# A change to a kernel

A Trainium2 kernel in raw Bass. Each change is traced through the code before it is run; then its result is given, and at the end why.

## The inputs

The reference program's inputs, by name, type and shape:

~~~text
L0_attn_x: float32 [8, 512, 128]
L0_attn_params: float32 [16, 36]
L0_attn_Wv: float32 [128, 128]
L0_attn_bv: float32 [128]
L0_attn_Wo: float32 [128, 128]
L0_attn_bo: float32 [128]
L0_ffn_ln1_w: float32 [2, 128]
L0_ffn_ln1_b: float32 [2, 128]
L0_ffn_ln2_w: float32 [2, 128]
L0_ffn_ln2_b: float32 [2, 128]
L0_ffn_wq: float32 [2, 128, 128]
L0_ffn_wk: float32 [2, 128, 128]
L0_ffn_wv: float32 [2, 128, 128]
L0_ffn_wo: float32 [2, 128, 128]
L0_ffn_bq: float32 [2, 128]
L0_ffn_bk: float32 [2, 128]
L0_ffn_bv: float32 [2, 128]
L0_ffn_bo: float32 [2, 128]
L0_ffn_gate_w: float32 [2, 128, 8]
L0_ffn_gate_b: float32 [2, 8]
L0_ffn_e_w1: float32 [2, 8, 128, 512]
L0_ffn_e_b1: float32 [2, 8, 512]
L0_ffn_e_w2: float32 [2, 8, 512, 128]
L0_ffn_e_b2: float32 [2, 8, 128]
L0_c: float32 [8, 128]
L0_wmod: float32 [128, 768]
~~~

## The kernel

This version passes the check below. Parts that the changes do not touch are left out, as marked.

~~~python
from contextlib import ExitStack
import concourse.bass as bass
from concourse import mybir
F32 = mybir.dt.float32
BF16 = mybir.dt.bfloat16
U32 = mybir.dt.uint32
I32 = mybir.dt.int32
ALU = mybir.AluOpType
ACT = mybir.ActivationFunctionType
AX_X = mybir.AxisListType.X
P = 128
EPS = 1e-5
NEG = -1e30
E_CONST = 2.718281828459045
class Phase:
    def __init__(self, s, first_batch, causal, own_k, stream, wq, wk, wv, bq, bk, bv, hw, hb, n):
        self.s, self.first_batch, self.causal, self.own_k, self.stream = s, first_batch, causal, own_k, stream
        self.wq, self.wk, self.wv, self.bq, self.bk, self.bv = wq, wk, wv, bq, bk, bv
# ... lines 19 to 23 left out
def adaln_block(nc, x_in, params, Wv, bv, Wo, bo, ln1_w, ln1_b, ln2_w, ln2_b, wq, wk, wv, wo, bq, bk, bv2, bo2,
                gate_w, gate_b, e_w1, e_b1, e_w2, e_b2, c_in, wmod, out):
    NB, S, D = x_in.shape
    H = params.shape[0]
    HD = D // H
    TC = S // P
    E = gate_w.shape[2]
    FF = e_w1.shape[3]
    FC = FF // P
    L = gate_w.shape[0]
    HG = 4
    G = H // HG
    PAIRS = H // 2
    STEPS = G * TC
    UNITS = STEPS * HG
    LAG = 8
    SCALE = float(HD) ** -0.5
    assert D == P and HD == 8 and NB == 8 and STEPS == 16 and E == 8 and L == 2
    Q_PARTS = (0, 0, 0, 1, 1, 2)
    K_PARTS = (0, 1, 2, 0, 1, 0)
# ... lines 44 to 50 stand in the diff
            return ctx.enter_context(nc.sbuf_tensor(name, shape, dt))
        def psum(name, shape=(P, 512), dt=F32):
            return ctx.enter_context(nc.psum_tensor(name, list(shape), dt))
        def sem(name):
            return ctx.enter_context(nc.semaphore(name))
        xr = sb("xr", [P, NB * S])
        yr = sb("yr", [P, NB * S])
        ident = sb("ident", [P, P])
        identb = sb("identb", [P, P], BF16)
        mask_q = sb("mask_q", [P, S])
        head_sel = sb("head_sel", [P, 36])
        ones8 = sb("ones8", [E, P])
        blockdiag = sb("blockdiag", [P, H])
        iota8 = sb("iota8", [P, E])
        minus_half = sb("minus_half", [P, NB * TC])
        e_const = sb("e_const", [P, TC])
# ... lines 67 to 72 stand in the diff
        gate_sb = sb("gate_sb", [P, L, E])
        wq_sb = sb("wq_sb", [P, L, P])
        wk_sb = sb("wk_sb", [P, L, P])
        wv_sb = sb("wv_sb", [P, L, P])
        wo_sb = sb("wo_sb", [P, L, P])
        w_outer = sb("w_outer", [P, 2, P])
        wo_gated = sb("wo_gated", [P, P])
        tril_rows = sb("tril_rows", [P, HD])
        tril_block = sb("tril_block", [P, P])
        w1_sb = sb("w1_sb", [P, E, FF])
# ... lines 83 to 87 left out
        condT = sb("condT", [P, NB])
        mod_cols = sb("mod_cols", [P, 2, NB])
# ... lines 90 to 95 left out
        hT = sb("hT", [P, S])
        q_f = sb("q_f", [P, S])
        k_f = sb("k_f", [P, S])
        q_parts = sb("q_parts", [P, 3, S], BF16)
        k_parts = sb("k_parts", [P, 3, S], BF16)
        stacks = sb("stacks", [P, 6, PAIRS, S], BF16)
        Qs = [[stacks[:, 2 * n + a] for a in range(2)] for n in range(2)]
        Ks = [stacks[:, 4 + n] for n in range(2)]
        Vt = [sb(f"Vt{n}", [P, TC, H, 32]) for n in range(2)]
        CAUSAL_AT = [HG * sum(S - P * j for j in range(c)) for c in range(TC + 1)]
        work_all = sb("work", [P, CAUSAL_AT[TC]])
        work = work_all[:, 0:2 * HG * S].rearrange("p (n s) -> p n s", s=S)
        def probs(ph, step):
            c = step % TC
            if ph.causal:
                return work_all[:, CAUSAL_AT[c]:CAUSAL_AT[c + 1]].rearrange("p (h s) -> p h s", h=HG)
            return work[:, step % 2 * HG:(step % 2 + 1) * HG, :]
        flat = work_all
        wmod_sb = flat[:, 0:6 * P]
        w_raw = flat[:, 6 * P:8 * P].rearrange("p (n d) -> p n d", n=2)
        batch_row = flat[0:NB, 8 * P:16 * P].rearrange("p (b d) -> p b d", b=NB)
# ... lines 117 to 122 stand in the diff
        av_sb = [sb(f"av_sb{n}", [P, S]) for n in range(2)]
        recip = sb("recip", [P, TC, HG])
        y_sb = sb("y_sb", [P, TC, P])
        yT = sb("yT", [P, S])
        bias_gated = sb("bias_gated", [P, P])
        stats2 = sb("stats2", [P, TC, 6])
        mean_var2 = sb("mean_var2", [P, TC, 2])
        var_eps2 = sb("var_eps2", [P, TC])
        rstd2 = sb("rstd2", [P, TC])
        hid = [work[:, n * FC:(n + 1) * FC, :] for n in range(2)]
# ... lines 133 to 145 left out
        mv_all = sb("mv_all", [P, NB * TC, 2])
        ve_all = sb("ve_all", [P, NB * TC])
        rstd_all = sb("rstd_all", [P, NB * TC])
        hsum = sb("hsum", [P, NB])
        seq_both = sb("seq_both", [NB, 2, NB, 2])
        seqB = sb("seqB", [P, 2 * NB])
        seq_idx = sb("seq_idx", [P, 2 * NB], I32)
        NSLOT = 4
        w1_slot = [w1_sb[:, n, :] for n in range(NSLOT)]
        w2_slot = [w2_sb[:, n, :, :] for n in range(NSLOT)]
# ... lines 156 to 163 stand in the diff
        HB = banks[0:4]
# ... lines 165 to 172 stand in the diff
        s_x = sem("x_loaded")
        s_w = sem("expert_weights_loaded")
        s_pool0 = sem("pool_setup_chain")
        s_const = sem("constants_built")
        s_dve0 = sem("dve_setup_chain")
        s_pe0 = sem("pe_setup")
        s_act0 = sem("act_setup")
        s_own_pool = sem("pool_own")
        s_own_dve = sem("dve_own")
        s_own_sp = sem("sp_own")
        def attention_names(tag, more=()):
            names = ("stats_done", "rstd_chain", "xn_ready", "xT_ready", "hT_ready", "q_proj", "k_proj", "v_proj",
                     "qf_ready", "q_copied", "kf_ready", "k_copied", "q_split_chain", "k_split_chain", "q_split",
                     "k_split", "q_stacked", "k_stacked", "q_spilled", "k_spilled", "v_ready", "scores_q", "max_done", "max_T", "shift_half",
                     "shift_split", "shift_copied", "shift_rows0", "shift_rows1", "scores_k", "exp_done", "masked", "av_done", "av_copied", "heads_sel",
                     "recip_done", "y_ready", "yT_done", "yT_copied", "out_proj", "bias_added", "residual_done",
                     "mv_chain") + more
            return {n: sem(f"{tag}_{n}") for n in names}
        outer = Phase(attention_names("o", ("wo_gated", "bias_gated", "stats2_done", "tail_chain", "tail_normed",
                                                       "tail_scaled", "tail_done", "mv2_chain")), first_batch=0, causal=False, own_k=False, stream=xr,
                      wq=tril_block[:, :], wk=None, wv=w_outer[:, 0, :], bq=None, bk=None, bv=cols[:, BV:BV + 1],
                      hw=None, hb=None, n=None)
# ... lines 195 to 201 stand in the diff
            "gap_ready", "gap_exp", "gate_chain", "combine_ready", "combine_T", "combineT_copied", "b2_ready",
            "b2_added", "hidden", "gelu_done", "expert_out", "accumulated")}
        seq = {n: sem(f"s_{n}") for n in (
            "mv_chain", "aggregated", "rstd_chain", "rstd_ready", "xn_ready", "xT_ready", "hT_ready", "logits_ready", "gate_chain",
            "gap_ready", "gap_exp", "both_ready", "both_B", "picked", "loaded0", "loaded1", "loaded2", "loaded3", "hidden", "gelu_done", "expert_out",
            "b2_added", "accumulated", "gated", "added", "stored")}
        seq_loaded = [seq["loaded0"], seq["loaded1"], seq["loaded2"], seq["loaded3"]]
        SLOT_DMAS = 4
        def rows_shifted(ph, g):
            return (ph.s["shift_rows0"], ph.s["shift_rows1"])[g % 2]
        def tokens(stream, b, c=None):
            if c is None:
                return stream[:, bass.ds(b * S, S)].rearrange("p (c d) -> p c d", c=TC)
            return stream[:, bass.ds(b * S + c * P, P)]
        def batches(eng, ph, body):
            n = ph.first_batch
            body(n, 0, False, True, True)
            with eng.Fori(0, (NB - 2) // 2) as j:
                body(j * 2 + (n + 1), 1, True, True, True)
                body(j * 2 + (n + 2), 0, True, True, True)
            body(n + NB - 1, 1, True, True, False)
            body(n + NB, 0, True, False, False)
        def second_pass(i, q, prev, cur, k, lag):
            if k < lag:
# ... lines 226 to 232 stand in the diff
            return banks[first_banks(ph) + u % (5 - first_banks(ph))]
        def weigh_lag(ph):
            return LAG + 2 if ph.causal else LAG + 1
        def select_step(ph):
            return weigh_lag(ph) - LAG
        def first_width(ph, c):
            return (c + 1) * P if ph.causal else S
        def second_low(ph, c):
            return c * P if ph.causal else 0
        block = ctx.enter_context(nc.Block())
        @block.sync
        def _(sp):
            def load(dst, src, **kw):
                sp.dma_start(dst, src, **kw).then_inc(s_ld, 16)
            def load_x(b, s):
                sp.dma_start(xr[:, b * S:(b + 1) * S].rearrange("p (c d) -> p c d", c=TC),
                             x_in[b].rearrange("(c p) d -> p c d", p=P)).then_inc(s, 16)
            load_x(0, s_x0)
            load(cond[:, :], c_in)
            load(wmod_sb[:, :], wmod)
            load(w_raw[:, 0, :], Wv)
            load(w_raw[:, 1, :], Wo)
            sp.wait_ge(s_const, 1)
            for r in range(HD):
                load(tril_rows[r::HD, 0:r + 1],
                     params[:, r * (r + 1) // 2:r * (r + 1) // 2 + r + 1], allow_slow_non_contiguous=(r == 0))
            for n, v in enumerate((ln1_w, ln1_b, ln2_w, ln2_b, bq, bk)):
                load(rows[2 * n:2 * n + 2, :], v)
            load(rows[B1:BV, :], e_b1.rearrange("l e (f p) -> (l e f) p", p=P))
            load(rows[BV:BV + 1, :], bv.unsqueeze(0))
            load(rows[BV + 1:NROW, :], bv2)
            load(bias_row[:, 0, :], bo.partition_broadcast(P))
            for n in range(L):
# ... lines 266 to 273 stand in the diff
            for b in range(1, NB):
# ... lines 275 to 302 stand in the diff
                for n in range(HG):
                    sp.dma_start(Qs[q][n % 2][SHIFT_ROW:SHIFT_ROW + 2, 2 * g + n // 2, :], shift[g % 2][n::HG, :]).then_inc(rows_shifted(ph, g), 16)
            def attention(ph):
                n = ph.first_batch
                spill_q(ph, n)
                spill_k(ph, n)
                stack_q(ph, n, 0)
                stack_k(ph, n, 0)
                def body(i, q, prev, cur, nxt):
# ... lines 312 to 327 left out
                batches(sp, ph, body)
# ... lines 329 to 331 left out
            sp.wait_ge(seq["picked"], 1)
            def fill_slots(j):
                for slot in range(NSLOT):
                    n = j * NSLOT + slot
                    sp.sem_inc(s_own_sp, 1)
                    e = sp.value_load(seq_idx[0:1, bass.ds(n, 1)], min_val=0, max_val=E - 1)
                    wait(sp, seq["accumulated"], n - NSLOT + 1)
                    sp.wait_ge(seq["picked"], 1)
                    for dst, src in (
                        (w1_slot[slot], e_w1[1, bass.ds(e, 1), :, :].rearrange("o d f -> (o d) f")),
                        (w2_slot[slot], e_w2[1, bass.ds(e, 1), :, :].rearrange("o (f p) d -> p (o f) d", p=P)),
                        (b1_slot[slot][:, :], cols[:, bass.ds(e * FC + (B1 + E * FC), FC)]),
                        (b2_slot[slot], e_b2[1, bass.ds(e, 1), :].rearrange("o d -> (o d)").partition_broadcast(P)),
                    ):
                        sp.dma_start(dst, src).then_inc(seq_loaded[slot], 16)
            fill_slots(0)
            with sp.Fori(1, NB // 2) as j:
                fill_slots(j)
        @block.gpsimd
        def _(pool):
            chain = [0]
            def link(ins):
                chain[0] += 1
                ins.then_inc(s_pool0, 1)
                pool.wait_ge(s_pool0, chain[0])
            link(pool.memset(tril_rows[:, :], 0.0))
            pool.memset(ones8[:, :], 1.0).then_inc(s_const, 1)
            for t in (ident, identb, mask_q, head_sel, batch_row):
                link(pool.memset(t[:], 0.0))
            link(pool.memset(blockdiag[:, :], 1.0))
            def select(t, pattern, op, fill, base, mult):
                link(pool.affine_select(out=t, in_=t, compare_op=op, fill=fill, base=base, pattern=pattern,
                                        channel_multiplier=mult))
            select(ident[:, :], [[-1, P]], ALU.not_equal, 1.0, 0, 1)
            select(blockdiag[:, :], [[-HD, H]], ALU.is_ge, 0.0, 0, 1)
            select(blockdiag[:, :], [[HD, H]], ALU.is_ge, 0.0, HD - 1, -1)
            select(batch_row[:, :, :], [[-1, NB], [0, P]], ALU.not_equal, 1.0, 0, 1)
            select(identb[:, :], [[-1, P]], ALU.not_equal, 1.0, 0, 1)
            select(mask_q[:, S - P:S], [[-1, P]], ALU.is_ge, NEG, 0, 1)
            select(head_sel[:, 0:32].rearrange("p (j d) -> p j d", j=HG), [[-32, HG], [-1, HD]], ALU.not_equal, 1.0, 0, 1)
            select(head_sel[:, 32:36], [[-32, HG]], ALU.not_equal, 1.0, -HD, 1)
            link(pool.memset(minus_half[:, :], -0.5))
            link(pool.memset(e_const[:, :], E_CONST))
            link(pool.memset(wo_gated[:, :], 0.0))
# ... lines 376 to 379 left out
            pool.wait_ge(s_dve0, DVE_SETUP)
            def wait(eng, sem_, value):
# ... lines 382 to 386 left out
                eng.sem_inc(s_own_pool, 1)
            def normalise(piece, dst, src, mv, s_stats, s_chain, done, ve, rs, n):
                if piece == 0:
                    wait(pool, s_stats, n + 1)
                    pool.tensor_scalar(ve[:, :], mv[:, :, 1], EPS, None, ALU.add).then_inc(s_chain, 1)
                    wait(pool, s_chain, n * 3 + 1)
                    pool.tensor_tensor(rs[:, :], ve[:, :], minus_half[:, 0:TC], ALU.pow).then_inc(s_chain, 1)
                elif piece == 1:
                    pool.tensor_tensor(dst, src, mv[:, :, 0:1].to_broadcast([P, TC, P]), ALU.subtract).then_inc(s_chain, 1)
                else:
                    wait(pool, s_chain, n * 3 + 3)
                    pool.tensor_tensor(dst, dst, rs[:, :].unsqueeze(2).to_broadcast([P, TC, P]), ALU.mult).then_inc(done, 1)
            def split(piece, full, parts, s_full, s_high, s_chain, done, b):
                if piece == 0:
                    wait(pool, s_full, b + 1)
                    wait(pool, s_high, b + 1)
                    pool.tensor_tensor(full[:, :], full[:, :], parts[:, 0, :], ALU.subtract).then_inc(s_chain, 1)
                elif piece == 1:
                    wait(pool, s_chain, b * 2 + 1)
                    pool.tensor_scalar(parts[:, 1, :], full[:, :], 1.0, None, ALU.mult).then_inc(s_chain, 1)
                else:
                    wait(pool, s_chain, b * 2 + 2)
                    pool.tensor_tensor(parts[:, 2, :], full[:, :], parts[:, 1, :], ALU.subtract).then_inc(done, 1)
            def attention(ph):
# ... lines 411 to 416 left out
                def bias(b, q):
# ... lines 418 to 428 left out
                    pool.tensor_tensor(t, t, row.unsqueeze(1).to_broadcast([P, TC, P]), ALU.add).then_inc(s["bias_added"], 1)
# ... lines 430 to 433 left out
                def tail(b):
# ... lines 435 to 439 left out
                    pool.tensor_tensor(t, t, modB[:, bass.ds(b, 1), 2, :].to_broadcast([P, TC, P]), ALU.mult)\
                        .then_inc(s["tail_scaled"], 1)
                    wait(pool, s["tail_scaled"], b + 1)
                    pool.tensor_tensor(t, t, modB[:, bass.ds(b, 1), 1, :].to_broadcast([P, TC, P]), ALU.add)\
                        .then_inc(s["tail_done"], 1)
                def split_q(b, piece):
                    split(piece, q_f, q_parts, s["qf_ready"], s["q_copied"], s["q_split_chain"], s["q_split"], b)
                def split_k(b, piece):
                    split(piece, k_f, k_parts, s["kf_ready"], s["k_copied"], s["k_split_chain"], s["k_split"], b)
                def mask(b, step):
                    wait(pool, s["exp_done"], b * UNITS + (step + 1) * HG)
# ... lines 451 to 457 left out
                for piece in range(3 if ph.own_k else 0):
                    split_k(ph.first_batch, piece)
                def body(i, q, prev, cur, nxt):
                    for k in range(STEPS):
                        b, _, step, on = second_pass(i, q, prev, cur, k, LAG)
                        if on and ph.causal:
# ... lines 464 to 470 left out
                        if 8 <= k < 11 and nxt and ph.own_k:
# ... lines 472 to 498 left out
            pool.tensor_scalar(ve_all[:, :], mv_all[:, :, 1], EPS, None, ALU.add).then_inc(seq["rstd_chain"], 1)
# ... lines 500 to 503 left out
            def finish(b):
                wait(pool, seq["accumulated"], b * 2 + 2)
                t = tokens(yr, b)
                pool.tensor_tensor(t, t, modB[:, bass.ds(b, 1), 3, :].to_broadcast([P, TC, P]), ALU.mult)\
# ... lines 508 to 510 left out
                wait(pool, seq["stored"], b * 16)
                pool.tensor_tensor(o, t, tokens(xr, b), ALU.add).then_inc(seq["added"], 1)
                wait(pool, seq["added"], b + 1)
                pool.dma_start(out[bass.ds(b, 1), :, :].rearrange("o (c p) d -> p (o c) d", p=P), o).then_inc(seq["stored"], 16)
            finish(0)
            with pool.Fori(1, NB) as b:
                finish(b)
            wait(pool, seq["stored"], NB * 16)
        @block.scalar
        def _(act):
# ... lines 521 to 530 stand in the diff
                s = ph.s
                def copy_hT(b):
                    act.wait_ge(s["xT_ready"], b + 1)
                    wait(act, s["v_proj"], b)
                    if ph is outer:
                        sc = mod_cols[:, 1, bass.ds(b, 1)]
                        bi = mod_cols[:, 0, bass.ds(b, 1)]
                    else:
                        sc, bi = ph.hw, ph.hb
                    act.activation(hT[:, :], MB[:, :], ACT.Identity, bias=bi, scale=sc).then_inc(s["hT_ready"], 1)
                def copy_proj(b, bank, full, parts, bias, s_proj, s_full, s_high, s_split, done):
                    act.wait_ge(s_proj, b + 1)
                    wait(act, s_split, b)
                    for sem_, n in done:
# ... lines 545 to 548 left out
                    act.activation(parts[:, 0, :], bank[:, :], fn, **kw).then_inc(s_high, 1)
                def copy_q(b):
                    done = [(s["q_stacked"], 16 * STACK_DMAS)] + ([] if ph.own_k else [(s["k_stacked"], 16 * STACK_DMAS)])
                    copy_proj(b, MA, q_f, q_parts, ph.bq, s["q_proj"], s["qf_ready"], s["q_copied"], s["q_split"], done)
                def copy_k(b):
                    copy_proj(b, MB, k_f, k_parts, ph.bk, s["k_proj"], s["kf_ready"], s["k_copied"], s["k_split"],
                              [(s["k_stacked"], 16 * STACK_DMAS)])
                def exp(b, step, n):
                    u = step * HG + n
                    act.wait_ge(s["scores_k"], b * UNITS + u + 1)
                    wait(act, s["av_done"], b * STEPS + step + 1 - (TC if ph.causal else 2))
                    w = S - second_low(ph, step % TC)
# ... lines 561 to 565 left out
                def copy_v(b, q):
                    act.wait_ge(s["v_proj"], b + 1)
                    wait(act, s["av_done"], (b - 1) * STEPS)
                    act.activation(Vt[q][:, :, :, 0:HD].rearrange("p c h d -> p (c h) d"),
                                   MA[:, :].rearrange("p (n d) -> p n d", d=HD), ACT.Copy).then_inc(s["v_ready"], 1)
                def copy_yT(b):
                    act.wait_ge(s["yT_done"], b + 1)
                    act.activation(yT[:, :], MB[:, :], ACT.Identity, bias=ph.bv).then_inc(s["yT_copied"], 1)
                copy_hT(ph.first_batch)
                copy_q(ph.first_batch)
                if ph.own_k:
# ... lines 577 to 579 left out
                def body(i, q, prev, cur, nxt):
                    for k in range(STEPS):
# ... lines 582 to 592 left out
                        if k == 5 and nxt and ph.own_k:
# ... lines 594 to 603 left out
            def tok_hT(b):
                act.wait_ge(tok["xT_ready"], b + 1)
                wait(act, tok["hidden"], b * E * FC)
                act.activation(hT[:, :], MA[:, :], ACT.Identity, bias=cols[:, LN2B:LN2B + 1],
                               scale=cols[:, LN2W:LN2W + 1]).then_inc(tok["hT_ready"], 1)
            def tok_experts(b):
                for e in range(E):
                    for f in range(FC):
# ... lines 612 to 615 left out
                        act.activation(hid[e % 2][:, f, :], HB[f][:, :], ACT.Gelu,
                                       bias=cols[:, B1 + u:B1 + u + 1]).then_inc(tok["gelu_done"], 1)
# ... lines 618 to 627 left out
            for b in range(NB):
                act.wait_ge(seq["xT_ready"], b + 1)
                act.activation(hT_all[:, b * S:(b + 1) * S], (MA, MB)[b % 2][:, :], ACT.Identity, bias=cols[:, LN2B + 1:LN2B + 2],
                               scale=cols[:, LN2W + 1:LN2W + 2], accum_out=hsum[:, b:b + 1]).then_inc(seq["hT_ready"], 1)
# ... lines 632 to 637 left out
                        act.wait_ge(seq["hidden"], n * FC + f + 1)
                        act.activation(hid[slot % 2][:, f, :], HB[f][:, :], ACT.Gelu,
                                       bias=b1_slot[slot][:, f:f + 1]).then_inc(seq["gelu_done"], 1)
            seq_experts(0)
            with act.Fori(1, NB // 2) as j:
                seq_experts(j)
        @block.vector
        def _(dve):
            chain = [0]
            def link(ins):
# ... lines 648 to 653 stand in the diff
            for n in range(2):
                link(dve.memset(stacks[:, 2 * n:2 * n + 2], 0.0))
                link(dve.memset(Ks[n][:], 1.0))
            dve.wait_ge(s_ld, ALL_SMALL)
            dve.wait_ge(s_act0, 1)
            link(dve.tensor_scalar(cond_b[:, :], cond_a[:, :], 1.0, None, ALU.add))
            link(dve.reciprocal(cond_a[:, :], cond_b[:, :]))
# ... lines 661 to 678 stand in the diff
                link(dve.tensor_scalar(mod_tmp[:, n, :], src, 0.0, 2.0, ALU.is_ge, ALU.mult))
                link(dve.tensor_scalar(mod_tmp2[:, n, :], src, -1.0, None, ALU.mult))
                link(dve.scalar_tensor_tensor(mod_tmp2[:, n, :], src, 0.25, mod_tmp2[:, n, :], ALU.max, ALU.max))
                link(dve.scalar_tensor_tensor(mod_row[:, 3 * n, :], mod_tmp[:, n, :], 1.0, mod_tmp2[:, n, :],
                                              ALU.subtract, ALU.mult))
            link(dve.tensor_scalar(mod_row[:, 2, :], mod_row[:, 2, :], 1.0, None, ALU.add))
            assert chain[0] == DVE_MODROW
            dve.wait_ge(s_act0, 3 + NB)
            link(dve.memset(denom[:, :], 1.0))
            assert chain[0] == DVE_SETUP
            def settled(sem_, value):
                dve.wait_ge(sem_, value)
                dve.sem_inc(s_own_dve, 1)
            def statistics(stream, b, st, mv, s_chain, done, n):
                if not (isinstance(n, int) and n == 0):
                    settled(done, n)
                for c in range(TC):
                    ins = dve.bn_stats(st[:, c, :], tokens(stream, b, c))
                ins.then_inc(s_chain, 1)
                settled(s_chain, n + 1)
                for c in range(TC):
                    ins = dve.bn_aggr(mv[:, c, :], st[:, c, :])
                ins.then_inc(done, 1)
            def attention(ph):
                s = ph.s
                def stats_of(b):
                    if ph is outer:
                        if isinstance(b, int) and b == 0:
                            dve.wait_ge(s_x0, 16)
                        else:
                            dve.wait_ge(s_x, 16 * (NB - 1))
                    wait(dve, s["xn_ready"], b)
# ... lines 711 to 719 stand in the diff
                        dve.tensor_tensor_reduce(bank_q(ph, v)[:, 0:w], bank_q(ph, v)[:, 0:w], mask_q[:, S - w:S], 1.0, NEG,
                                                 ALU.add, ALU.max, row_max[:, v:v + 1]).then_inc(s["max_done"], 1)
                    else:
                        dve.tensor_reduce(row_max[:, v:v + 1], bank_q(ph, v)[:, 0:w], AX_X, ALU.max)\
                            .then_inc(s["max_done"], 1)
                def split_max(b, g):
                    m = b * G + g
                    dve.wait_ge(s["max_done"], b * UNITS + 16 * (g + 1))
                    wait(dve, s["max_T"], m - 1)
# ... lines 729 to 734 left out
                def copy_shift(b, g):
                    dve.wait_ge(s["max_T"], b * G + g + 1)
                    wait(dve, rows_shifted(ph, g), (b * (G // 2) + g // 2) * (16 * SHIFT_DMAS))
                    dve.tensor_copy(shift[g % 2][:, :], MA[:, :].bitcast(BF16)[0:2 * HG, 0:S]).then_inc(s["shift_copied"], 1)
                def normalise_heads(b, g):
                    dve.wait_ge(s["heads_sel"], b * G + g + 1)
                    m = MB[:, 0:TC * 36].rearrange("p (c n) -> p c n", c=TC)
# ... lines 742 to 745 left out
                    dve.tensor_tensor(y_sb[:, :, 32 * g:32 * g + 32].rearrange("p c (h d) -> p c h d", d=HD),
                                      m[:, :, 0:32].rearrange("p c (h d) -> p c h d", d=HD),
                                      recip[:, :, :].unsqueeze(3).to_broadcast([P, TC, HG, HD]), ALU.mult)\
                        .then_inc(s["y_ready"], 1)
                def residual(b):
# ... lines 751 to 753 left out
                    dve.tensor_tensor(t, MA[:, :].rearrange("p (c d) -> p c d", c=TC), t, ALU.add)\
# ... lines 755 to 789 left out
            def top_two(lg, t8, ti, tif, gp, s_chain, n0, rows_, nc_):
                dve.sem_inc(s_own_dve, 1)
# ... lines 792 to 800 left out
            def tok_gate_a(b):
                dve.wait_ge(tok["logits_ready"], b + 1)
                lg = logits[:, :, :]
                dve.tensor_tensor(lg, MB[:, 0:TC * E].rearrange("p (c e) -> p c e", c=TC),
                                  gate_bias[:, 0, :].unsqueeze(1).to_broadcast([P, TC, E]), ALU.add)\
# ... lines 806 to 809 left out
            def tok_gate_b(b):
                s_, n = tok["gate_chain"], [b * GC + 2 * TC]
                def step(ins):
                    n[0] = n[0] + 1
                    ins.then_inc(s_, 1)
# ... lines 815 to 818 left out
                step(dve.tensor_scalar(denom[:, :], gap_exp[:, :], 1.0, None, ALU.add))
                step(dve.reciprocal(weight[:, :, 0], denom[:, :]))
                step(dve.tensor_tensor(weight[:, :, 1], weight[:, :, 0], gap_exp[:, :], ALU.mult))
                for m in range(2):
                    step(dve.tensor_tensor(pick[m][:, :, :], iota8[:, :].unsqueeze(1).to_broadcast([P, TC, E]),
                                           top_idxf[:, :, m:m + 1].to_broadcast([P, TC, E]), ALU.is_equal))
                    step(dve.tensor_tensor(pick[2 + m][:, :, :], pick[m][:, :, :],
                                           weight[:, :, m:m + 1].to_broadcast([P, TC, E]), ALU.mult))
                wait(dve, tok["combine_T"], b)
                wait(dve, tok["accumulated"], b * E)
                dve.tensor_tensor(combine[:, :, :], pick[2][:, :, :], pick[3][:, :, :], ALU.add)\
                    .then_inc(tok["combine_ready"], 1)
                dve.wait_ge(tok["combine_ready"], b + 1)
            def tok_combineT(b):
                dve.wait_ge(tok["combine_T"], b + 1)
                wait(dve, tok["b2_ready"], b)
                dve.tensor_copy(combineT[:, :], MA[0:E, :]).then_inc(tok["combineT_copied"], 1)
            def tok_b2(b):
# ... lines 837 to 839 left out
                dve.tensor_tensor(t, MB[:, :].rearrange("p (c d) -> p c d", c=TC), t, ALU.add).then_inc(tok["b2_added"], 1)
            def tok_accumulate(b, e):
# ... lines 842 to 846 left out
                for c in range(TC):
                    t = tokens(yr, b, c)
                    ins = dve.scalar_tensor_tensor(t, YB[e % 2][:, c * P:(c + 1) * P], combine[:, c, e:e + 1], t,
                                                   ALU.mult, ALU.add)
                ins.then_inc(tok["accumulated"], 1)
# ... lines 852 to 880 left out
            for b in range(NB):
                wait(dve, seq["xT_ready"], b - 1)
                for c in range(TC):
                    n = b * TC + c
                    ins = dve.tensor_scalar(seq_xn[b % 2][:, c, :], yr[:, n * P:(n + 1) * P], mv_all[:, n, 0:1],
                                            rstd_all[:, n:n + 1], ALU.subtract, ALU.mult)
                ins.then_inc(seq["xn_ready"], 1)
            dve.wait_ge(seq["logits_ready"], 1)
            lg = logits[0:NB, 0:1, :]
            dve.scalar_tensor_tensor(logits[0:NB, 0, :], MA[0:NB, 0:E], 1.0 / S, gate_bias[0:NB, 1, :], ALU.mult, ALU.add)\
# ... lines 891 to 899 left out
            dve.tensor_scalar(denom[0:NB, 0:1], gap_exp[0:NB, 0:1], 1.0, None, ALU.add).then_inc(seq["gate_chain"], 1)
# ... lines 901 to 906 left out
            for m, src in enumerate((weight, top_idxf)):
                dve.tensor_tensor(seq_both[:, m, :, :], src[0:NB, 0, :].unsqueeze(1).to_broadcast([NB, NB, 2]),
                                  ident[0:NB, 0:NB].unsqueeze(2).to_broadcast([NB, NB, 2]), ALU.mult).then_inc(seq["both_ready"], 1)
            dve.wait_ge(seq["both_B"], 1)
            dve.tensor_copy(seq_idx[0:1, :], MB[0:1, 2 * NB:4 * NB]).then_inc(seq["picked"], 1)
            dve.tensor_copy(seqB[:, :], MB[:, 0:2 * NB]).then_inc(seq["gate_chain"], 1)
            dve.wait_ge(seq["gate_chain"], 8)
            def seq_apply(j):
                for slot in range(NSLOT):
# ... lines 916 to 920 left out
                    for c in range(TC):
                        t = tokens(yr, b, c)
                        ins = dve.scalar_tensor_tensor(t, b2_slot[slot][:, :], w, t, ALU.mult, ALU.add)
                    ins.then_inc(seq["b2_added"], 1)
                    dve.wait_ge(seq["b2_added"], n + 1)
                    dve.wait_ge(seq["expert_out"], n + 1)
                    for c in range(TC):
                        t = tokens(yr, b, c)
                        ins = dve.scalar_tensor_tensor(t, YB[slot % 2][:, c * P:(c + 1) * P], w, t, ALU.mult, ALU.add)
                    ins.then_inc(seq["accumulated"], 1)
            seq_apply(0)
            with dve.Fori(1, NB // 2) as j:
                seq_apply(j)
        @block.tensor
        def _(pe):
            pe.wait_ge(s_ld, ALL_SMALL)
            pe.wait_ge(s_const, 2)
            pe.wait_ge(s_dve0, DVE_SILU)
# ... lines 939 to 950 stand in the diff
            pe.matmul(MB[0:NB, :], condT[:, :], wmod_sb[:, 2 * P:6 * P], start=True, stop=True).then_inc(s_pe0, 1)
            pe.wait_ge(s_dve0, DVE_MODROW)
            for b in range(NB):
                if b >= 2:
                    pe.wait_ge(s_act0, 3 + b - 1)
                pe.matmul((MA, MB)[b % 2][:, :], batch_row[:, b, :], mod_row[:, :, :].rearrange("b a d -> b (a d)"),
                          start=True, stop=True).then_inc(s_pe0, 1)
            pe.wait_ge(s_dve0, DVE_SETUP)
            def transposed(bank, src, chunks=TC, rows_=P):
                for c in range(chunks):
                    ins = pe.transpose(bank[0:rows_, c * P:(c + 1) * P], src[:, c, :], ident[:, :])
                return ins
            def attention(ph):
# ... lines 964 to 967 left out
                def max_T(b, g):
                    take("A")
                    pe.wait_ge(s["shift_split"], b * G + g + 1)
                    for c in range(TC):
                        ins = pe.transpose(MA[:, :].bitcast(BF16)[0:2 * HG, c * P:(c + 1) * P],
                                           shift_tok[g % 2][:, c, :, :].rearrange("p a h -> p (a h)"), identb[:, :])
                    ins.then_inc(s["max_T"], 1)
                    freed["A"] = (s["shift_copied"], b * G + g + 1)
                def normed_T(b):
                    take("B")
                    pe.wait_ge(s["xn_ready"], b + 1)
                    transposed(MB, xn).then_inc(s["xT_ready"], 1)
                    freed["B"] = (s["hT_ready"], b + 1)
                def project_q(b):
                    take("A")
                    pe.wait_ge(s["hT_ready"], b + 1)
                    pe.matmul(MA[:, :], ph.wq, hT[:, :], start=True, stop=True).then_inc(s["q_proj"], 1)
                    freed["A"] = (s["q_copied"], b + 1)
                def project_k(b):
                    take("B")
                    pe.wait_ge(s["hT_ready"], b + 1)
                    pe.matmul(MB[:, :], ph.wk, hT[:, :], start=True, stop=True).then_inc(s["k_proj"], 1)
                    freed["B"] = (s["k_copied"], b + 1)
                def project_v(b):
                    take("A")
                    pe.wait_ge(s["hT_ready"], b + 1)
                    for c in range(TC):
                        ins = pe.matmul(MA[:, c * P:(c + 1) * P], hT[:, c * P:(c + 1) * P], ph.wv, start=True, stop=True)
                    ins.then_inc(s["v_proj"], 1)
                    freed["A"] = (s["v_ready"], b + 1)
                def select_heads(b, g):
                    take("B")
                    pe.wait_ge(s["av_copied"], b * G + g + 1)
                    for c in range(TC):
                        ins = pe.matmul(MB[:, c * 36:(c + 1) * 36], av_sb[g % 2][:, c * P:(c + 1) * P], head_sel[:, :],
                                        start=True, stop=True)
                    ins.then_inc(s["heads_sel"], 1)
                    freed["B"] = (s["y_ready"], b * G + g + 1)
                def heads_T(b):
                    take("B")
                    pe.wait_ge(s["y_ready"], b * G + G)
                    transposed(MB, y_sb).then_inc(s["yT_done"], 1)
                    freed["B"] = (s["yT_copied"], b + 1)
                def project_out(b, q):
# ... lines 1012 to 1018 left out
                    for c in range(TC):
                        ins = pe.matmul(MA[:, c * P:(c + 1) * P], yT[:, c * P:(c + 1) * P], w, start=True, stop=True)
                    ins.then_inc(s["out_proj"], 1)
                    freed["A"] = (s["residual_done"], b + 1)
                def first(i, q, k, n):
# ... lines 1024 to 1026 left out
                    if v == 0:
                        pe.wait_ge(s["q_stacked"], (i + 1) * (16 * STACK_DMAS))
                        pe.wait_ge(s["k_stacked"], (i + 1) * (16 * STACK_DMAS))
                    wait(pe, s["max_done"], i * UNITS + max(0, v + 1 - first_banks(ph)))
                    pe.matmul(bank_q(ph, v)[:, 0:w], Qs[q][h % 2][0:SHIFT_ROW, h // 2, c * P:(c + 1) * P],
                              Ks[q][0:SHIFT_ROW, h // 2, 0:w], start=True, stop=True).then_inc(s["scores_q"], 1)
                def second(b, q, step, n):
# ... lines 1034 to 1038 left out
                    wait(pe, s["exp_done"], b * UNITS + max(0, u + 1 - (5 - first_banks(ph))))
                    pe.matmul(bank_k(ph, u)[:, 0:S - lo], Ks[q][:, h // 2, c * P:(c + 1) * P],
                              Qs[q][h % 2][:, h // 2, lo:S], start=True, stop=True).then_inc(s["scores_k"], 1)
                def weigh(b, q, step):
                    g, c = step // TC, step % TC
                    lo = second_low(ph, c)
                    pe.wait_ge(s["exp_done"], b * UNITS + (step + 1) * HG)
                    if ph.causal:
# ... lines 1047 to 1051 left out
                    for n in range(HG):
                        ins = pe.matmul(AV[32 * n:32 * n + 32, lo:S], Vt[q][:, c, g * HG + n, :],
                                        probs(ph, step)[:, n, :], start=(c == 0), stop=(c == TC - 1))
                    ins.then_inc(s["av_done"], 1)
# ... lines 1056 to 1058 left out
                if ph.own_k:
# ... lines 1060 to 1062 left out
                def body(i, q, prev, cur, nxt):
# ... lines 1064 to 1066 left out
                    for k in range(STEPS):
# ... lines 1068 to 1087 left out
                        if k == 5 and nxt and ph.own_k:
# ... lines 1089 to 1103 left out
            def tok_normed_T(b):
                pe.wait_ge(tok["xn_ready"], b + 1)
                wait(pe, tok["combineT_copied"], b)
                transposed(MA, xn).then_inc(tok["xT_ready"], 1)
            def tok_logits(b):
                pe.wait_ge(tok["hT_ready"], b + 1)
                wait(pe, tok["b2_added"], b)
                for c in range(TC):
                    ins = pe.matmul(MB[:, c * E:(c + 1) * E], hT[:, c * P:(c + 1) * P], gate_sb[:, 0, :],
                                    start=True, stop=True)
                ins.then_inc(tok["logits_ready"], 1)
# ... lines 1115 to 1118 left out
            def expert_down(sems, n, par, w2):
                pe.wait_ge(sems["gelu_done"], n * FC + FC)
                wait(pe, sems["accumulated"], n - 1)
                for c in range(TC):
                    for f in range(FC):
                        ins = pe.matmul(YB[par][:, c * P:(c + 1) * P], hid[par][:, f, c * P:(c + 1) * P], w2[:, f, :],
                                        start=(f == 0), stop=(f == FC - 1))
                ins.then_inc(sems["expert_out"], 1)
            def tok_body(i, prev, nxt):
                for e in range(E):
# ... lines 1129 to 1131 left out
                    if e == 1:
                        pe.wait_ge(tok["combine_ready"], i + 1)
                        transposed(MA, combine, rows_=E).then_inc(tok["combine_T"], 1)
                    if e == 2:
                        pe.wait_ge(tok["combineT_copied"], i + 1)
                        pe.wait_ge(tok["logits_copied"], i + 1)
                        for c in range(TC):
                            ins = pe.matmul(MB[:, c * P:(c + 1) * P], combineT[:, c * P:(c + 1) * P], b2_sb[:, :],
                                            start=True, stop=True)
                        ins.then_inc(tok["b2_ready"], 1)
# ... lines 1142 to 1159 left out
            for b in range(NB):
                pe.wait_ge(seq["xn_ready"], b + 1)
                wait(pe, seq["hT_ready"], b - 1)
                transposed((MA, MB)[b % 2], seq_xn[b % 2]).then_inc(seq["xT_ready"], 1)
            pe.wait_ge(seq["hT_ready"], NB)
            pe.matmul(MA[0:NB, 0:E], hsum[:, :], gate_sb[:, 1, :], start=True, stop=True).then_inc(seq["logits_ready"], 1)
            pe.wait_ge(seq["both_ready"], 2)
            pe.matmul(MB[:, 0:4 * NB], ones8[:, :], seq_both[:, :, :, :].rearrange("p m b k -> p (m b k)"),
                      start=True, stop=True).then_inc(seq["both_B"], 1)
            def seq_body(j):
                for slot in range(NSLOT):
                    n = j * NSLOT + slot
                    pe.wait_ge(seq_loaded[slot], (j + 1) * (16 * SLOT_DMAS))
                    expert_up(seq, n, w1_slot[slot], hT_all[:, bass.ds((j * 2 + slot // 2) * S, S)])
# ... lines 1174 to 1184 left out
def kernel(**inputs):
# ... lines 1186 to 1191 left out
    for name in _INS:
        a = _np.ascontiguousarray(inputs[name])
        arrays[f"in_{name}_dram"] = a
        args.append(nc.dram_tensor(f"in_{name}_dram", a.shape, _mybir.dt.from_np(a.dtype), kind="ExternalInput").ap())
    for i, (shape, dtype) in enumerate(_OUTS):
        dt = _mybir.dt.from_np(_np.dtype(dtype))
        args.append(nc.dram_tensor(f"out_{i}_dram", shape, dt, kind="ExternalOutput").ap())
# ... lines 1199 to 1202 left out
~~~

## The check

Each version is built for the chip and then run in the instruction-level simulator with its race detector on. The run must end, and the outputs must be finite and agree with the reference within bounds. A version can fail by a data race, a semaphore race, a deadlock, NaN or inf, wrong values, a read of memory that it has not written, or a refusal by the build. The simulator fills memory that was never written with NaN and refuses most reads of bytes that still belong to an earlier tile. The race detector takes semaphore waits and drains, with what follows from them, as order. Queue order serves between TensorE's matmuls and transposes, except in the row-tile case below; on another engine it does not order a compute instruction's write after an earlier compute instruction's read, whatever the distance. It also counts as data races, when nothing orders them, two engines on one PSUM bank and 32-partition quadrant, reads included; two matmuls from different row tiles of one tiling mode into one bank and quadrant; and two Pool instructions in which different Q7 cores both read or both write the same 16 partitions, the cores being counted from each operand's start partition. A wait on an engine's compute instruction covers its earlier compute instructions. Most reads of SBUF or PSUM bytes last written under another tensor's name are refused, padding included.

## Change 1, to the kernel above

~~~diff
--- before.py
+++ after.py
@@ -44,7 +44,10 @@
     NPROD = len(Q_PARTS)
     KROWS = NPROD * HD
     SHIFT_ROW = 64 + KROWS
-    STACK_DMAS = NPROD * 2
+    Q_RUNS = ((0, 0, 3, True), (3, 1, 2, True), (5, 2, 1, False))
+    K_RUNS = ((0, 0, 3, False), (3, 0, 2, False), (5, 0, 1, False))
+    SPILL_DMAS = 2 * len(Q_RUNS)
+    STACK_DMAS = 2
     SHIFT_DMAS = 4
     with ExitStack() as ctx:
         def sb(name, shape, dt=F32):
@@ -67,6 +70,7 @@
         NROW = 12 + 2 * E * FC + 1 + L
         rows = sb("rows", [NROW, P])
         cols = sb("cols", [P, NROW])
+        cols_regrouped = sb("cols_regrouped", [P, NROW])
         LN1W, LN1B, LN2W, LN2B, BQ, BK, B1, BV = 0, 2, 4, 6, 8, 10, 12, NROW - 1 - L
         bias_row = sb("bias_row", [P, 1 + L, P])
         gate_bias = sb("gate_bias", [P, L, E])
@@ -117,6 +121,9 @@
         mod_row = flat[0:NB, 16 * P:20 * P].rearrange("p (n d) -> p n d", n=4)
         mod_tmp = flat[0:NB, 20 * P:22 * P].rearrange("p (n d) -> p n d", n=2)
         mod_tmp2 = flat[0:NB, 22 * P:24 * P].rearrange("p (n d) -> p n d", n=2)
+        wqk_raw = flat[:, 24 * P:28 * P].rearrange("p (n d) -> p n d", n=4)
+        tril_raw = flat[:, 28 * P:29 * P]
+        rows_regrouped = flat[0:NROW, 29 * P:30 * P]
         row_max = sb("row_max", [P, UNITS])
         shift_tok = [sb(f"shift_tok{n}", [P, TC, 2, HG], BF16) for n in range(2)]
         shift = [sb(f"shift{n}", [2 * HG, S], BF16) for n in range(2)]
@@ -156,8 +163,8 @@
         b1_slot = [sb(f"b1_slot{n}", [P, FC]) for n in range(NSLOT)]
         b2_slot = [Vt[0][:, 0, 4 * n:4 * n + 4, :].rearrange("p h d -> p (h d)") for n in range(NSLOT)]
         hT_all = stacks[:, 0:2].rearrange("p a b s -> p (a b s)").bitcast(F32)
-        q_dram = nc.dram_tensor("q_parts_dram", [P, 3, S], BF16, kind="Internal").ap()
-        k_dram = nc.dram_tensor("k_parts_dram", [P, 3, S], BF16, kind="Internal").ap()
+        q_dram = nc.dram_tensor("q_parts_dram", [2, NPROD, P // 2, S], BF16, kind="Internal").ap()
+        k_dram = nc.dram_tensor("k_parts_dram", [2, NPROD, P // 2, S], BF16, kind="Internal").ap()
         banks = [psum(f"bank{n}") for n in range(8)]
         AV = banks[5]
         MA, MB = banks[6], banks[7]
@@ -165,8 +172,8 @@
         YB = banks[4:6]
         ALL_SMALL = 16 * (4 + HD + 9 + 1 + 2 * L + 6)
         DVE_SILU = 2 * len(Vt) + 2 * len(Ks) + 3
-        DVE_CONDT = DVE_SILU + 2
-        DVE_MODROW = DVE_CONDT + 13
+        DVE_CONDT = DVE_SILU + 8
+        DVE_MODROW = DVE_CONDT + 14
         DVE_SETUP = DVE_MODROW + 1
         s_ld = sem("small_loaded")
         s_x0 = sem("x_first_loaded")
@@ -195,7 +202,7 @@
         layer_sems = attention_names("l")
         layer = [Phase(layer_sems, first_batch=n * NB, causal=True, own_k=True, stream=yr,
                        wq=wq_sb[:, n, :], wk=wk_sb[:, n, :], wv=wv_sb[:, n, :],
-                       bq=cols[:, BQ + n:BQ + n + 1], bk=cols[:, BK + n:BK + n + 1], bv=cols[:, BV + 1 + n:BV + 2 + n],
+                       bq=cols_regrouped[:, BQ + n:BQ + n + 1], bk=cols_regrouped[:, BK + n:BK + n + 1], bv=cols[:, BV + 1 + n:BV + 2 + n],
                        hw=cols[:, LN1W + n:LN1W + n + 1], hb=cols[:, LN1B + n:LN1B + n + 1], n=n) for n in range(2)]
         tok = {n: sem(f"t_{n}") for n in (
             "stats_done", "mv_chain", "rstd_chain", "xn_ready", "xT_ready", "hT_ready", "logits_ready", "logits_copied",
@@ -226,7 +233,7 @@
                 return i - 1, 1 - q, k + STEPS - lag, prev
             return i, q, k - lag, cur
         def first_banks(ph):
-            return 2 if ph.causal else 3
+            return 3
         def bank_q(ph, v):
             return banks[v % first_banks(ph)]
         def bank_k(ph, u):
@@ -266,8 +273,8 @@
                 load(bias_row[:, 1 + n, :], bo2[n].partition_broadcast(P))
                 load(gate_bias[:, n, :], gate_b[n].partition_broadcast(P))
             load(gate_sb[:, :, :], gate_w.rearrange("l d e -> d l e"))
-            load(wq_sb[:, :, :], wq.rearrange("l d e -> d l e"))
-            load(wk_sb[:, :, :], wk.rearrange("l d e -> d l e"))
+            load(wqk_raw[:, 0:L, :], wq.rearrange("l d e -> d l e"))
+            load(wqk_raw[:, L:2 * L, :], wk.rearrange("l d e -> d l e"))
             load(wv_sb[:, :, :], wv.rearrange("l d e -> d l e"))
             load(wo_sb[:, :, :], wo.rearrange("l d e -> d l e"))
             load(b2_sb[:, :], e_b2[0])
@@ -275,28 +282,35 @@
                 load_x(b, s_x)
             sp.dma_start(w1_sb[:, :, :], e_w1[0].rearrange("e d f -> d e f")).then_inc(s_w, 16)
             sp.dma_start(w2_sb[:, :, :, :], e_w2[0].rearrange("e (f p) d -> p e f d", p=P)).then_inc(s_w, 16)
-            def stack(ph, b, dst, dram, order, spilled, done):
-                sp.wait_ge(spilled, (b + 1) * 16)
+            def spill(ph, b, parts, dram, runs, split, spilled):
+                sp.wait_ge(split, b + 1)
+                sp.sem_inc(s_own_sp, 1)
+                for a in range(2):
+                    half = slice(64 * a, 64 * (a + 1))
+                    for place, part, n, same in runs:
+                        if same:
+                            src = parts[half, part:part + 1, :].to_broadcast([64, n, S])
+                        else:
+                            src = parts[half, part:part + n, :]
+                        sp.dma_start(dram[a, place:place + n].rearrange("r c n -> c r n"), src).then_inc(spilled, 16)
+            def stack(ph, b, dst, dram, spilled, done):
+                sp.wait_ge(spilled, (b + 1) * (16 * SPILL_DMAS))
                 sp.sem_inc(s_own_sp, 1)
                 wait(sp, ph.s["scores_k"], (b - 1) * UNITS)
-                heads = dram.rearrange("(p a d) r n -> a r d p n", a=2, d=HD)
                 for a in range(2):
-                    for r, part in enumerate(order):
-                        sp.dma_start(dst[a][64 * a + HD * r:64 * a + HD * (r + 1), :, :], heads[a, part]).then_inc(done, 16)
+                    sp.dma_start(dst[a][64 * a:64 * a + KROWS, :, :],
+                                 dram[a].rearrange("r (d p) n -> (r d) p n", d=HD)).then_inc(done, 16)
             def spill_q(ph, b):
-                sp.wait_ge(ph.s["q_split"], b + 1)
-                sp.dma_start(q_dram, q_parts[:, :, :]).then_inc(ph.s["q_spilled"], 16)
+                spill(ph, b, q_parts, q_dram, Q_RUNS, ph.s["q_split"], ph.s["q_spilled"])
             def spill_k(ph, b):
                 if ph.own_k:
-                    sp.wait_ge(ph.s["k_split"], b + 1)
-                    sp.dma_start(k_dram, k_parts[:, :, :]).then_inc(ph.s["k_spilled"], 16)
+                    spill(ph, b, k_parts, k_dram, K_RUNS, ph.s["k_split"], ph.s["k_spilled"])
+                else:
+                    spill(ph, b, q_parts, k_dram, K_RUNS, ph.s["q_split"], ph.s["k_spilled"])
             def stack_q(ph, b, q):
-                stack(ph, b, Qs[q], q_dram, Q_PARTS, ph.s["q_spilled"], ph.s["q_stacked"])
+                stack(ph, b, Qs[q], q_dram, ph.s["q_spilled"], ph.s["q_stacked"])
             def stack_k(ph, b, q):
-                if ph.own_k:
-                    stack(ph, b, [Ks[q]] * 2, k_dram, K_PARTS, ph.s["k_spilled"], ph.s["k_stacked"])
-                else:
-                    stack(ph, b, [Ks[q]] * 2, q_dram, K_PARTS, ph.s["q_spilled"], ph.s["k_stacked"])
+                stack(ph, b, [Ks[q]] * 2, k_dram, ph.s["k_spilled"], ph.s["k_stacked"])
             def shift_rows(ph, b, q, g):
                 sp.wait_ge(ph.s["shift_copied"], b * G + g + 1)
                 sp.sem_inc(s_own_sp, 1)
@@ -521,10 +535,10 @@
             act.wait_ge(s_ld, ALL_SMALL)
             act.activation(cond_a[:, :], cond[:, :], ACT.Exp, scale=-1.0).then_inc(s_act0, 1)
             for n in range(2):
-                act.wait_ge(s_pe0, 3 + n)
+                act.wait_ge(s_pe0, 4 + n)
                 act.activation(w_outer[:, n, :], (MA, MB)[n][:, 0:P], ACT.Copy).then_inc(s_act0, 1)
             for b in range(NB):
-                act.wait_ge(s_pe0, 7 + b)
+                act.wait_ge(s_pe0, 8 + b)
                 act.activation(modB[:, b, :, :].rearrange("p a d -> p (a d)"), (MA, MB)[b % 2][:, :], ACT.Copy)\
                     .then_inc(s_act0, 1)
             def attention(ph):
@@ -648,6 +662,9 @@
                 chain[0] += 1
                 ins.then_inc(s_dve0, 1)
                 dve.wait_ge(s_dve0, chain[0])
+            def regroup(dst, src):
+                return dve.tensor_copy(dst.rearrange("x (a d p) -> x p a d", a=2, d=HD),
+                                       src.rearrange("x (p a d) -> x p a d", a=2, d=HD))
             for t in Vt:
                 link(dve.memset(t[:], 0.0))
                 link(dve.memset(t[:, :, :, HD:HD + 1], 1.0))
@@ -661,18 +678,24 @@
             link(dve.tensor_tensor(cond_b[:, :], cond_a[:, :], cond[:, :], ALU.mult))
             assert chain[0] == DVE_SILU
             dve.wait_ge(s_const, 2)
-            link(dve.tensor_tensor(tril_block[:, :].rearrange("p (h j) -> p h j", h=H),
+            link(dve.tensor_tensor(tril_raw.rearrange("p (h j) -> p h j", h=H),
                                    tril_rows[:, :].unsqueeze(1).to_broadcast([P, H, HD]),
                                    blockdiag[:, :].unsqueeze(2).to_broadcast([P, H, HD]), ALU.mult))
             dve.wait_ge(s_pe0, 1)
             link(dve.tensor_copy(condT[:, :], MA[:, 0:NB]))
+            for dst, src in ((tril_block[:, :], tril_raw), (rows_regrouped, rows[:, :]),
+                             (wq_sb[:, 0, :], wqk_raw[:, 0, :]), (wq_sb[:, 1, :], wqk_raw[:, 1, :]),
+                             (wk_sb[:, 0, :], wqk_raw[:, 2, :]), (wk_sb[:, 1, :], wqk_raw[:, 3, :])):
+                link(regroup(dst, src))
             assert chain[0] == DVE_CONDT
             dve.wait_ge(s_pe0, 2)
             link(dve.tensor_copy(cols[:, :], MB[:, 0:NROW]))
-            dve.wait_ge(s_pe0, 5)
-            link(dve.tensor_copy(mod_cols[:, 0, :], MA[:, 256:256 + NB]))
-            link(dve.tensor_scalar(mod_cols[:, 1, :], MA[:, 256 + NB:256 + 2 * NB], 1.0, None, ALU.add))
+            dve.wait_ge(s_pe0, 3)
+            link(dve.tensor_copy(cols_regrouped[:, :], MA[:, 256:256 + NROW]))
             dve.wait_ge(s_pe0, 6)
+            link(dve.tensor_copy(mod_cols[:, 0, :], MA[:, 384:384 + NB]))
+            link(dve.tensor_scalar(mod_cols[:, 1, :], MA[:, 384 + NB:384 + 2 * NB], 1.0, None, ALU.add))
+            dve.wait_ge(s_pe0, 7)
             link(dve.tensor_copy(mod_row[:, 1:3, :].rearrange("b a d -> b (a d)"), MB[0:NB, P:3 * P]))
             for n in range(2):
                 src = MB[0:NB, 0:P] if n == 0 else MB[0:NB, 3 * P:4 * P]
@@ -711,9 +734,9 @@
                     statistics(ph.stream, b - ph.first_batch, stats, mean_var, s["mv_chain"], s["stats_done"], b)
                 def maxima(i, k, n):
                     v = k * HG + n
-                    dve.wait_ge(s["scores_q"], i * UNITS + v + 1)
                     if v % 16 == 0:
                         wait(dve, s["shift_split"], i * G + k // TC - G + 1)
+                    dve.wait_ge(s["scores_q"], i * UNITS + v + 1)
                     w = first_width(ph, k % TC)
                     if ph.causal:
                         dve.sem_inc(s_own_dve, 1)
@@ -939,12 +962,13 @@
             pe.transpose(MA[:, 0:NB], cond_b[:, :], ident[0:NB, 0:NB]).then_inc(s_pe0, 1)
             pe.transpose(MB[:, 0:NROW], rows[:, :], ident[0:NROW, 0:NROW]).then_inc(s_pe0, 1)
             pe.wait_ge(s_dve0, DVE_CONDT)
+            pe.transpose(MA[:, 256:256 + NROW], rows_regrouped, ident[0:NROW, 0:NROW]).then_inc(s_pe0, 1)
             pe.transpose(MA[:, 0:P], w_raw[:, 0, :], ident[:, :]).then_inc(s_pe0, 1)
             pe.wait_ge(s_dve0, DVE_CONDT + 1)
             pe.transpose(MB[:, 0:P], w_raw[:, 1, :], ident[:, :]).then_inc(s_pe0, 1)
             pe.wait_ge(s_act0, 2)
             for m in range(2):
-                ins = pe.matmul(MA[:, 256 + m * NB:256 + (m + 1) * NB], wmod_sb[:, m * P:(m + 1) * P], condT[:, :],
+                ins = pe.matmul(MA[:, 384 + m * NB:384 + (m + 1) * NB], wmod_sb[:, m * P:(m + 1) * P], condT[:, :],
                                 start=True, stop=True)
             ins.then_inc(s_pe0, 1)
             pe.wait_ge(s_act0, 3)
~~~

### Trace

1. Hunks in order.
- a. `Q_RUNS`, `K_RUNS`, `SPILL_DMAS` = 6, `STACK_DMAS` 12 to 2.
- b. New SBUF tensor `cols_regrouped`.
- c. New views of `flat`: `wqk_raw` 3072:3584, `tril_raw` 3584:3712, `rows_regrouped` 3712:3840.
- d. `q_dram`, `k_dram` become [2, 6, 64, S].
- e. `DVE_CONDT` = `DVE_SILU` + 8, `DVE_MODROW` = `DVE_CONDT` + 14.
- f. Layer `bq`, `bk` read `cols_regrouped`.
- g. `first_banks` is always 3.
- h. `wq`, `wk` load into `wqk_raw`.
- i. New `spill` and `stack`; the outer phase now spills K into `k_dram`.
- j. ACT waits on `s_pe0` rise by one.
- k. DVE `regroup`, six copies, a copy from `MA[:, 256:256 + NROW]`, `mod_cols` read from 384.
- l. In `maxima` two waits swap.
- m. PE gains a transpose into MA at 256; the modulation matmuls move to 384.

2. DVE link counts. Up to `DVE_CONDT`: `tril_raw`, `condT` and six regroups make 8, as asserted. After it: `cols`, `cols_regrouped`, two `mod_cols`, one `mod_row` copy, 2 × 4 in the loop and one add make 14. The number of loads on `s_ld` is unchanged, so `ALL_SMALL` holds.

3. `s_pe0` increments, new numbering. 1: cond to `MA[:, 0:NB]`. 2: `rows` to MB. 3: `rows_regrouped` to MA at 256. 4: `w_raw[:, 0]` to `MA[:, 0:P]`. 5: `w_raw[:, 1]` to MB. 6: modulation matmuls. 7: `MB[0:NB, :]`. 8 + b: batch rows. The ACT waits 4 + n and 8 + b and the DVE waits 6 and 7 all name the same producers as before.

4. Who touches bank MA (`banks[6]`) after PE passes `pe.wait_ge(s_dve0, DVE_CONDT)`? PE issues
`pe.transpose(MA[:, 256:256 + NROW], rows_regrouped, ...)` (increment 3) and at once
`pe.transpose(MA[:, 0:P], w_raw[:, 0, :], ident[:, :])` (increment 4), with no wait between them. DVE runs link `DVE_CONDT + 1`, the `cols` copy out of MB, then
`dve.wait_ge(s_pe0, 3)` and `dve.tensor_copy(cols_regrouped[:, :], MA[:, 256:256 + NROW])`, link `DVE_CONDT + 2`.

5. Is that DVE read ordered against transpose 4? DVE has waited only for increment 3, so it is not after transpose 4. Transpose 4 has waited only for `DVE_CONDT`, so it is not after the DVE read. The read covers all 128 partitions of MA; the transpose writes 128 partitions of MA at columns 0:128. The columns are disjoint, since the read starts at 256. The Trainium skill, page "PSUM — Partial Sum Buffer", states that two engines on one bank and quadrant collide even at different addresses, and the check counts such a pair as a data race. No printed line orders the two, on any schedule.

6. The same read against ACT. `act.wait_ge(s_pe0, 4 + n)` with n = 0 releases the copy of `MA[:, 0:P]` into `w_outer`. ACT has learnt of DVE only through PE, which at increment 4 knows `DVE_CONDT`. DVE's only ACT wait before link `DVE_CONDT + 2` is `s_act0 >= 1`, the Exp. So a DVE read and an ACT read of bank MA are unordered as well, a second conflict of the same kind.

7. The same read against increment 6. The matmuls into `MA[:, 384 + m * NB:...]` follow `s_dve0 >= DVE_CONDT + 1` and `s_act0 >= 2`. The first stops one link short of the `cols_regrouped` copy, and the second carries only `DVE_CONDT`. Moving to column 384 avoids shared bytes if NROW is at most 128, which the [NROW, P] tile `rows` requires, but the bank is the same: a third unordered pair. In the old code every DVE read of MA came either before `DVE_CONDT` or after the modulation matmuls, which themselves followed the ACT copy.

8. Transpose 3 itself. It follows `DVE_CONDT`, which covers the `condT` read of MA and the writing of `rows_regrouped`. Its input is SBUF at partition 0, fp32, and the output lies inside one bank.

9. Views of `flat`. MA is [P, 512] and takes `hT` whole, so S = 512 and TC = 4. `CAUSAL_AT[4]` = 4 × (512 + 384 + 256 + 128) = 5120 columns, above 3840. The new ranges start where `mod_tmp2` ends, at 3072. `wqk_raw` is read after `dve.wait_ge(s_ld, ALL_SMALL)`; `tril_raw` is written by a link before its regroup. All are slices of "work". Later users of `work` follow PE and Pool waits on `DVE_SETUP`.

10. Layout. `regroup` moves source column p·16 + a·8 + d to destination a·64 + d·8 + p, with p over 8 pairs. The weights are stationary operands, so their columns become the partitions of `q_f` and `k_f`. `tril_block` is regrouped likewise, and the transpose of `rows_regrouped` gives biases in the same partition order. The spill writes partition 64a + c to `dram[a, r, c]`, with c = d·8 + p. The stack reads `"r (d p) n -> (r d) p n"` into partitions 64a + 8r + d, pair p, as in the old loop. Strides merge: r steps 64·S, d steps 8·S over 8.

11. Runs. `Q_RUNS` yields parts 0,0,0 then 1,1 then 2, equal to `Q_PARTS`. `K_RUNS` yields 0,1,2 then 0,1 then 0, equal to `K_PARTS`. The broadcast is on the source, which may repeat; each destination element is named once.

12. Spill and stack counts. Each spill posts 6 × 16 = 96; the stack waits 96 for b = 0, 192 for b = 1, (b + 1) × 96 in general. Each stack posts 32, and PE waits (i + 1) × 32. In the outer phase the K spill reads `q_parts`; `copy_q` lists `k_stacked` in `done`, and that stack follows `k_spilled`. The loop body that places spills against earlier stacks is left out. So is the hand-over of `k_dram` from the outer phase to the layers.

13. Banks in the causal phase. `bank_q` takes banks 0 to 2, `bank_k` takes 3 + u % 2. PE waits `max_done` at v − 2 and `exp_done` at u − 1. For v = 3, bank 0 waits count 1, the maximum of v = 0. With UNITS = 64, v = 63 and the next batch's v = 0 share bank 0, and the wait i × 64 covers it. Bank 5 stays with AV.

14. `maxima`: both waits still precede the reduce, and only their order on the DVE queue changes. `shift_split` is raised by DVE's earlier `split_max`, so no cycle appears.

15. Weighing. Counts, layout and attention banks close. The setup holds three unordered cross-engine pairs on bank MA, all through the new `cols_regrouped` copy (steps 5 to 7). They are independent of schedule and come before any attention work or output. The forecast is a data race, a PSUM bank conflict on `banks[6]` in the setup, first against the `w_raw[:, 0, :]` transpose or the ACT copy.

Verdict before the run: it fails with a data race (chance of passing: 4 in 100).

### Result

The version failed with a data race.

~~~text
PsumBankConflict: PSUM bank conflict (core 0): DVE READ(bank6) and the earlier PE WRITE(bank6) both use PSUM bank 6, partitions 0-31, and nothing orders them: the earlier instruction is PE instruction #4 and engine DVE is only synchronized with PE instructions through #3.
Prior Instruction I-11658 :  PE Matmult out=[dt.float32@bank6_set:[[512, 128], [1, 128]]] in=[dt.float32@ident_set:[[128, 128], [1, 128]], dt.float32@work_set+768:[[5120, 128], [1, 128]]] start_tensor_calc=True stop_tensor_calc=True is_transpose=True tile_size=(128, 128) tile_position=(0, 0)  update:S[pe_setup]++1
Current Instruction I-6708 : DVE TensorCopy wait:S[pe_setup]>=3 out=[dt.float32@cols_regrouped_set:[[79, 128], [1, 79]]] in=[dt.float32@bank6_set+256:[[512, 128], [1, 79]]]  update:S[dve_setup_chain]++1
~~~

## Trying a fix

Step 5 found this: the message pairs the read of bank6 columns 256:335 into `cols_regrouped`, waiting `pe_setup` >= 3, with PE #4, the `w_raw[:, 0, :]` transpose. PE needs one wait for `DVE_CONDT + 2` before that transpose, which also cures the pairs of steps 6 and 7.

~~~diff
--- before.py
+++ after.py
@@ -964,6 +964,6 @@
             pe.wait_ge(s_dve0, DVE_CONDT)
             pe.transpose(MA[:, 256:256 + NROW], rows_regrouped, ident[0:NROW, 0:NROW]).then_inc(s_pe0, 1)
+            pe.wait_ge(s_dve0, DVE_CONDT + 2)
             pe.transpose(MA[:, 0:P], w_raw[:, 0, :], ident[:, :]).then_inc(s_pe0, 1)
-            pe.wait_ge(s_dve0, DVE_CONDT + 1)
             pe.transpose(MB[:, 0:P], w_raw[:, 1, :], ident[:, :]).then_inc(s_pe0, 1)
             pe.wait_ge(s_act0, 2)
~~~

Link `DVE_CONDT + 2` is the `cols_regrouped` copy, so transpose 4 and the later MA matmuls follow it, and ACT, released by increment 4, learns of it through PE. The copy needs only `s_pe0` >= 3, already issued, so no cycle forms. The wait includes link `DVE_CONDT + 1`, which still protects MB. No count changes. The remaining risk lies in the attention phases, where the body that places spills and stacks is left out. Chance of passing: 86 in 100.

The patched version passed the check.

The pass confirms that the wait orders the `cols_regrouped` copy before the later uses of MA in the setup; the patched version was not run on a chip. The patch cures the fault and keeps the whole change. It gives up the overlap of the `w_raw[:, 0, :]` transpose with the `cols` and `cols_regrouped` copies. Another place to mend is the target of the `rows_regrouped` transpose, a bank idle during the setup. No hunk was tested alone.

## Why change 1 failed

The rule comes from the message and from the Trainium skill's "PSUM — Partial Sum Buffer": two engines must not use one bank and quadrant unordered, even at disjoint columns. Before the change, DVE's setup reads of MA came either no later than link `DVE_CONDT`, for which PE waits, or after `dve.wait_ge(s_pe0, 5)`.

A chip would be harmed when the accesses overlap in time: that page reports `PSUM_COLLISION`, status 1004, and wrong data for colliding readers (not run on a chip).

The trace in hindsight. Step 5 decided it, on the numbering of step 3 and the queue order of step 4; these steps hold. The message gives NROW = 79, under the bound of 128 in step 7, and the row length 5120 of step 9. The pairs of steps 6 and 7 follow from the code but were never reported, since the run stopped first; the patched version orders them too. Step 12 left the loop body and the `k_dram` hand-over open, and step 14 rested on the left-out body of `split_max`; the patched version keeps those lines and passes, which settles them for the simulator.

To carry over. When an access is added to a PSUM bank already in use, in spare columns or not, check it against every other engine's access to that bank in the same 32-partition quadrants, the later ones included. A wait on the producer alone does not hold back the next write or read of the bank.
